# A change to a kernel

A Trainium2 kernel in Tile for eight cores. Each change is traced through the code before it is run; then its result is given, and at the end why.

## The inputs

From the reference program:

~~~python
kernel_name = 'mk_adj_preln_d4_adj_r2_86c03c'
~~~

The reference program's inputs, by name, type and shape, before any split over the cores:

~~~text
x: bfloat16 [4096, 64]
adj: bfloat16 [4096, 4096]
L0_gnn_t: bfloat16 [1]
L1_gnn_weight: bfloat16 [64, 64]
L2_gnn_W: bfloat16 [64, 64]
L2_gnn_b: bfloat16 [64]
L3_gnn_W_gat: bfloat16 [64, 64]
L3_gnn_a_gat: bfloat16 [128, 1]
L3_gnn_w_ih_e: bfloat16 [192, 128]
L3_gnn_w_hh_e: bfloat16 [192, 64]
L3_gnn_b_ih_e: bfloat16 [192]
L3_gnn_b_hh_e: bfloat16 [192]
L3_gnn_w_ih_n: bfloat16 [192, 64]
L3_gnn_w_hh_n: bfloat16 [192, 64]
L3_gnn_b_ih_n: bfloat16 [192]
L3_gnn_b_hh_n: bfloat16 [192]
~~~

## The kernel

This version passes the check below. Lines that stand in the diff are not repeated here, as marked.

~~~python
import concourse.bass as bass
from concourse import mybir
BF = mybir.dt.bfloat16
F32 = mybir.dt.float32
ALU = mybir.AluOpType
ACT = mybir.ActivationFunctionType
EPS = 1e-5
NEG = -9.0e15
ABSENT = 3.0e38
def input_shard_spec():
    ax = ("core_a", "core_b", "hbm")
    return {"adj": (ax, None), "x": (ax, None)}
def kernel(tc, ins, outs):
    nc = tc.nc
    V, S, G, T = nc.vector, nc.scalar, nc.gpsimd, nc.tensor
    adj, x, out = ins["adj"], ins["x"], outs[0]
    with (
        tc.sbuf_pool(name="sb", bufs=1) as sb,
        tc.psum_pool(name="ps", bufs=1) as pp,
    ):
        def bank(i, shape, dt=F32, name="pk"):
            return pp.tile(shape, dt, name=name, tag=f"bank{i}")
        h0g = sb.tile([128, 8, 256], BF, name="h0g")
        h1g = sb.tile([128, 8, 256], BF, name="h1g")
# ... lines 25 to 40 stand in the diff
    adj_v = adj[:, :].rearrange("(p m) c -> p m c", m=4)
    def load_chunk(i):
        hf, r = divmod(i, 8)
        return nc.sync.dma_start(out=nat[hf][:, r], in_=adj_v[:, 2 * hf : 2 * hf + 2, 512 * r : 512 * (r + 1)])
    w1 = sb.tile([128, 64], BF, name="w1")
    w2 = sb.tile([128, 64], BF, name="w2")
    b2 = sb.tile([128, 64], BF, name="b2")
    wg = sb.tile([128, 64], BF, name="wg")
    a12 = sb.tile([64, 2], BF, name="a12")
    wie = sb.tile([96, 2, 128], BF, name="wie")
    whe = sb.tile([96, 2, 64], BF, name="whe")
    win = sb.tile([96, 2, 64], BF, name="win")
# ... lines 53 to 221 stand in the diff
    rH = sb.tile([65, 2, 256], BF, name="rH")
# ... lines 223 to 285 stand in the diff
            T.matmul(acc[0:64, 128 * j : 128 * j + 128], lhsT=h3[:, m, :], rhs=dI[:, i, m, :], start=False, stop=False)
    def signed_product(b0, mats, i, name):
        acc = [bank(b0 + hf, [128, 256], name=f"{name}{hf}") for hf in range(2)]
        for hf in range(2):
            product(acc[hf], mats[hf], pieces(h3g, 0), True, False)
            diag_fix(acc[hf], i, hf)
# ... lines 292 to 312 stand in the diff
    G.tensor_scalar(out=cnt[:, :, 2], in0=cT[:], scalar1=-1.0, scalar2=4096.0, op0=ALU.mult, op1=ALU.add)
    has = sb.tile([128, 4, 3], F32, name="has")
    off = sb.tile([128, 4, 3], F32, name="off")
    ev3 = sb.tile([128, 4, 3], F32, name="ev3")
# ... lines 317 to 405 stand in the diff
~~~

## The check

Each version is built for the chip and then run in the instruction-level simulator with its race detector on. The run must end, and the outputs must be finite and agree with the reference within bounds. A version can fail by a data race, a semaphore race, a deadlock, NaN or inf, wrong values, a read of memory that it has not written, or a refusal by the build. The simulator fills memory that was never written with NaN and refuses most reads of bytes that still belong to an earlier tile. Tile gives a tile its slot at its first write; tiles of one tag take their slots in the order in which the code first writes them, while other ready work may be reordered; a deadlock over slots is found when the kernel is built.

## Change 1, to the kernel above

~~~diff
--- before.py
+++ after.py
@@ -25,16 +25,22 @@
         h2g = [sb.tile([128, 8, 128], BF, name=f"h2g{i}") for i in range(2)]
         h3g = [sb.tile([128, 8, 128], BF, name=f"h3g{i}") for i in range(2)]
         og = [sb.tile([128, 8, 128], BF, name=f"og{i}") for i in range(2)]
-        with tc.collective(
-            replica_groups=[list(range(8))],
-            shared_outs=[t[:] for t in (h0g, h1g, *h2g, *h3g, *og)],
-            sems=8,
-        ) as cc:
+        E = mybir.EngineType
+        with (
+            tc.collective(
+                replica_groups=[list(range(8))],
+                shared_outs=[t[:] for t in (h0g, h1g, *h2g, *h3g, *og)],
+                sems=8,
+            ) as cc,
+            tc.manual_schedule(engines={E.PE, E.DVE, E.Activation, E.Pool, E.SP}),
+        ):
             _body(nc, tc, V, S, G, T, sb, bank, cc, ins, adj, x, out, h0g, h1g, h2g, h3g, og)
 SYNC = mybir.DependencyInfo(mybir.DependencyClass.Sync, mybir.DependencyReason.DATA)
 AX = mybir.AxisListType.X
+EARLY = 8
+ON_ACT = (0, 1, 4, 7, 10, 13)
 def _body(nc, tc, V, S, G, T, sb, bank, cc, ins, adj, x, out, h0g, h1g, h2g, h3g, og):
-    pid = nc.sync.partition_id()
+    lo, hi = slice(0, 64), slice(64, 128)
     x0 = sb.tile([128, 4, 64], BF, name="x0")
     nc.sync.dma_start(out=x0[:], in_=x[:, :].rearrange("(p t) f -> p t f", p=128))
     nat = [sb.tile([128, 8, 2, 512], BF, name=f"nat{i}") for i in range(2)]
@@ -53,169 +59,223 @@
     whn = sb.tile([96, 2, 64], BF, name="whn")
     bia = sb.tile([65, 4, 192], BF, name="bia")
     dg = sb.tile([128, 4], BF, name="dg")
-    EARLY = 6
+    ident = sb.tile([128, 128], BF, name="ident")
+    eps = sb.tile([128, 1], F32, name="eps")
+    ones = sb.tile([128, 512], BF, name="ones")
+    onesf = sb.tile([128, 2], F32, name="onesf")
+    V.memset(ones[:], 1.0)
+    V.memset(eps[:], EPS)
+    V.memset(onesf[:, 0:1], 1.0)
+    V.memset(onesf[:, 1:2], 1.0 / 32)
+    G.memset(ident[:], 1.0)
+    G.affine_select(out=ident[:], in_=ident[:], compare_op=ALU.is_equal, fill=0.0, base=0, pattern=[[-1, 128]], channel_multiplier=1)
+    warm = bank(3, [128, 512], name="warm")
+    for i in range(8):
+        T.matmul(warm[:], lhsT=ones[:, 0:128], rhs=ones[:], start=True, stop=True)
     for c in range(EARLY):
         load_chunk(c)
-    lo, hi = slice(0, 64), slice(64, 128)
     for half in (lo, hi):
         nc.sync.dma_start(out=w1[half, :], in_=ins["L1_gnn_weight"][:, :])
-    late = [load_chunk(c) for c in range(EARLY, 16)]
-    for half in (lo, hi):
-        nc.sync.dma_start(out=w2[half, :], in_=ins["L2_gnn_W"][:, :])
-    nc.sync.dma_start(out=b2[:], in_=ins["L2_gnn_b"][:].partition_broadcast(128))
-    with nc.allow_non_contiguous_dma(reason="diagonal and column vectors"):
-        base = adj[:, :].flatten()[bass.ds(pid * 512, 511 * 4097 + 1)]
-        diag = bass.AP(base.tensor, base.offset, [[4 * 4097, 128], [4097, 4]], runtime_checks=base.runtime_checks)
-        nc.sync.dma_start(out=dg[:], in_=diag)
-        nc.sync.dma_start(out=a12[:], in_=ins["L3_gnn_a_gat"][:, :].rearrange("(i k) o -> k (i o)", i=2))
-    for half in (lo, hi):
-        nc.sync.dma_start(out=wg[half, :], in_=ins["L3_gnn_W_gat"][:, :])
-    for t, n in ((wie, "w_ih_e"), (whe, "w_hh_e"), (win, "w_ih_n"), (whn, "w_hh_n")):
-        nc.sync.dma_start(out=t[:], in_=ins["L3_gnn_" + n][:, :].rearrange("(g r) k -> r g k", r=96))
-    for i, n in enumerate(("b_ih_e", "b_hh_e", "b_ih_n", "b_hh_n")):
-        nc.sync.dma_start(out=bia[64:65, i, :], in_=ins["L3_gnn_" + n][:].unsqueeze(0))
-    ident = sb.tile([128, 128], BF, name="ident")
-    V.memset(ident[:], 1.0)
-    G.affine_select(out=ident[:], in_=ident[:], compare_op=ALU.is_equal, fill=0.0, base=0, pattern=[[-1, 128]], channel_multiplier=1)
-    eps = sb.tile([128, 1], F32, name="eps")
-    V.memset(eps[:], EPS)
-    ones = sb.tile([128, 128], BF, name="ones")
-    V.memset(ones[:], 1.0)
-    onesf = sb.tile([128, 1], F32, name="onesf")
-    V.memset(onesf[:], 1.0)
     xc = sb.tile([128, 4, 64], F32, name="xc")
     mu = sb.tile([128, 4], F32, name="mu")
     def rows(hf):
         return slice(2 * hf, 2 * hf + 2)
-    def norm_relu(tag, hf, dst):
-        sl = rows(hf)
-        junk = sb.tile([128, 2, 64], F32, name="junk" + tag)
-        ssq = sb.tile([128, 2], F32, name="ssq" + tag)
-        sd = sb.tile([128, 2], F32, name="sd" + tag)
-        rstd = sb.tile([128, 2], F32, name="rstd" + tag)
-        for j in range(2):
-            m = 2 * hf + j
-            V.scalar_tensor_tensor(out=junk[:, j, :], in0=xc[:, m, :], scalar=1.0, in1=xc[:, m, :], op0=ALU.mult, op1=ALU.mult, accum_out=ssq[:, j : j + 1])
-        S.activation(out=sd[:], in_=ssq[:], func=ACT.Sqrt, bias=eps[:], scale=1.0 / 64)
-        V.reciprocal(rstd[:], sd[:])
-        return V.scalar_tensor_tensor(out=dst, in0=xc[:, sl, :], scalar=0.0, in1=rstd[:].unsqueeze(2).to_broadcast([128, 2, 64]), op0=ALU.max, op1=ALU.mult)
-    def center(dst, src, total):
-        V.tensor_reduce(out=total, in_=src, axis=AX, op=ALU.add)
-        V.scalar_tensor_tensor(out=dst, in0=total.unsqueeze(2).to_broadcast([128, 2, 64]), scalar=-1.0 / 64, in1=src, op0=ALU.mult, op1=ALU.add)
+    class Norm:
+        def __init__(self, tag, hf):
+            self.hf = hf
+            self.junk = sb.tile([128, 2, 64], F32, name="junk" + tag)
+            self.ssq = sb.tile([128, 2], F32, name="ssq" + tag)
+            self.sd = sb.tile([128, 2], F32, name="sd" + tag)
+            self.rstd = sb.tile([128, 2], F32, name="rstd" + tag)
+        def square(self):
+            for j in range(2):
+                m = 2 * self.hf + j
+                V.scalar_tensor_tensor(out=self.junk[:, j, :], in0=xc[:, m, :], scalar=1.0, in1=xc[:, m, :], op0=ALU.mult, op1=ALU.mult, accum_out=self.ssq[:, j : j + 1])
+        def root(self):
+            S.activation(out=self.sd[:], in_=self.ssq[:], func=ACT.Sqrt, bias=eps[:], scale=1.0 / 64)
+        def scale(self, dst):
+            V.reciprocal(self.rstd[:], self.sd[:])
+            return V.scalar_tensor_tensor(out=dst[:, rows(self.hf), :], in0=xc[:, rows(self.hf), :], scalar=0.0, in1=self.rstd[:].unsqueeze(2).to_broadcast([128, 2, 64]), op0=ALU.max, op1=ALU.mult)
+    def total(dst, src):
+        V.tensor_reduce(out=dst, in_=src, axis=AX, op=ALU.add)
+    def center(dst, src, tot):
+        V.scalar_tensor_tensor(out=dst, in0=tot.unsqueeze(2).to_broadcast([128, 2, 64]), scalar=-1.0 / 64, in1=src, op0=ALU.mult, op1=ALU.add)
     def send(i, dst, src):
         inc = cc.remote_dma_broadcast_einops(dst, src, remote_sem=cc.sems[i], repeat="R p f -> S p R f")
         cc.wait_inc(cc.sems[i], inc, acquire=[dst])
-    h0 = sb.tile([128, 4, 64], BF, name="h0")
-    h1 = sb.tile([128, 4, 64], BF, name="h1")
-    xt = sb.tile([128, 4, 64], F32, name="xt")
-    t0 = sb.tile([128, 4], F32, name="t0")
-    t1 = sb.tile([128, 4], F32, name="t1")
-    for hf in range(2):
-        center(xc[:, rows(hf), :], x0[:, rows(hf), :], t0[:, rows(hf)])
-    for hf in range(2):
-        norm_relu(f"0{hf}", hf, h0[:, rows(hf), :])
-    for hf in range(2):
-        sl = rows(hf)
-        V.scalar_tensor_tensor(out=xt[:, sl, :], in0=h0[:, sl, :], scalar=-0.1, in1=xc[:, sl, :], op0=ALU.mult, op1=ALU.add)
-        center(xc[:, sl, :], xt[:, sl, :], t1[:, sl])
-    for hf in range(2):
-        last = norm_relu(f"1{hf}", hf, h1[:, rows(hf), :])
-    send(0, h1g[:], h1[:].rearrange("p a b -> p (a b)"))
-    tc.add_manual_dep(late[0].ins, last.ins.name, SYNC, reason="the first all-gather goes ahead of the rest of adj")
-    for a, b in zip(late[1:], late[:-1]):
-        tc.add_manual_dep(a.ins, b.ins.name, mybir.DependencyInfo(mybir.DependencyClass.NoSync, mybir.DependencyReason.DATA), reason="load order")
-    G.tensor_tensor(out=mu[:], in0=t0[:], in1=t1[:], op=ALU.add)
-    G.tensor_scalar(out=mu[:], in0=mu[:], scalar1=1.0 / 64, scalar2=None, op0=ALU.mult)
-    def tiles(hg, rs=range(8), ts=range(4)):
-        return [(r, t, hg[:].rearrange("p r (t f) -> p r t f", f=64)[:, r, t, :]) for r in rs for t in ts]
+    def flat(t, hf):
+        return t[:, rows(hf), :].rearrange("p a b -> p (a b)")
+    def tiles(hg, rs):
+        return [(r, t, hg[:, r, 64 * t : 64 * t + 64]) for r in rs for t in range(4)]
     def pieces(hg, pc):
         return [(r, 2 * pc + t2, hg[pc][:, r, 64 * t2 : 64 * t2 + 64]) for r in range(8) for t2 in range(2)]
     aT = [sb.tile([128, 8, 4, 256], BF, name=f"aT{i}") for i in range(2)]
     mP = [sb.tile([128, 8, 4, 256], BF, name=f"mP{i}") for i in range(2)]
+    low = sb.tile([128, 16], F32, name="low")
+    rneg = sb.tile([128, 1024], BF, name="rneg")
     def product(acc, mat, hs, first, last):
         n = len(hs)
         for i, (r, t, h) in enumerate(hs):
             g = i % 2
             T.matmul(acc[64 * g : 64 * g + 64, :], lhsT=h, rhs=mat[:, r, t, :], start=first and i < 2, stop=last and i >= n - 2)
+    pts = {}
+    def transpose(c):
+        hf, r = divmod(c, 8)
+        pt = pts[c] = bank(4 + c % 3, [128, 4, 2, 128], BF, name="pt")
+        for t in range(4):
+            for j in range(2):
+                T.transpose(pt[:, t, j, :], nat[hf][:, r, j, bass.ds(t, 128, step=4)], ident[:])
+    def evacuate(c):
+        hf, r = divmod(c, 8)
+        dst = aT[hf][:, r].rearrange("p t (m q) -> p t m q", m=2)
+        if c in ON_ACT:
+            S.copy(dst, pts[c][:])
+        else:
+            V.tensor_scalar(out=dst, in0=pts[c][:], scalar1=1.0, scalar2=3.4e38, op0=ALU.mult, op1=ALU.min, accum_out=low[:, c : c + 1])
+    def negatives(c):
+        hf, r = divmod(c, 8)
+        S.activation(out=rneg[:], in_=aT[hf][:, r].rearrange("p a b -> p (a b)"), func=ACT.Relu, scale=-1.0, accum_out=low[:, c : c + 1])
+    def mask(c, n=1):
+        hf, r = divmod(c, 8)
+        V.tensor_scalar(out=mP[hf][:, r : r + n], in0=aT[hf][:, r : r + n], scalar1=0.0, scalar2=None, op0=ALU.is_gt)
     def centered(w, name):
         wc = sb.tile([128, 65], BF, name=name)
         mn = sb.tile([128, 1], F32, name=name + "m")
         V.tensor_reduce(out=mn[:], in_=w[:], axis=AX, op=ALU.add)
-        G.tensor_scalar(out=mn[:], in0=mn[:], scalar1=1.0 / 64, scalar2=None, op0=ALU.mult)
-        G.tensor_scalar(out=wc[:, 0:64], in0=w[:], scalar1=mn[:], scalar2=None, op0=ALU.subtract)
-        G.tensor_copy(wc[:, 64:65], mn[:])
+        V.tensor_scalar(out=mn[:], in0=mn[:], scalar1=1.0 / 64, scalar2=None, op0=ALU.mult)
+        V.tensor_scalar(out=wc[:, 0:64], in0=w[:], scalar1=mn[:], scalar2=None, op0=ALU.subtract)
+        V.tensor_copy(wc[:, 64:65], mn[:])
         return wc
+    class Dense:
+        def __init__(self, tag, hf, yps, wc, dst):
+            self.hf, self.yps, self.wc, self.dst = hf, yps, wc, dst
+            self.ys = sb.tile([128, 256], BF, name="ys" + tag)
+            self.n = Norm(tag, hf)
+        def copy(self):
+            V.tensor_copy(self.ys[:], self.yps[:])
+        def multiply(self):
+            self.z = bank(7, [128, 2, 65], name="z")
+            for j in range(2):
+                T.matmul(self.z[:, j, :], lhsT=self.ys[:, 128 * j : 128 * j + 128], rhs=self.wc[:], start=True, stop=True)
+        def add(self):
+            sl = rows(self.hf)
+            V.tensor_tensor(out=xc[:, sl, :], in0=xc[:, sl, :], in1=self.z[:, :, 0:64], op=ALU.add)
+            self.n.square()
+            V.tensor_tensor(out=mu[:, sl], in0=mu[:, sl], in1=self.z[:, :, 64], op=ALU.add)
+        def finish(self):
+            self.n.root()
+            return self.n.scale(self.dst)
+    h0 = sb.tile([128, 4, 64], BF, name="h0")
+    h1 = sb.tile([128, 4, 64], BF, name="h1")
+    h2 = sb.tile([128, 4, 64], BF, name="h2")
+    h3 = sb.tile([128, 4, 64], BF, name="h3")
+    xt = sb.tile([128, 4, 64], F32, name="xt")
+    t0 = sb.tile([128, 4], F32, name="t0")
+    t1 = sb.tile([128, 4], F32, name="t1")
+    n0 = [Norm(f"0{hf}", hf) for hf in range(2)]
+    n1 = [Norm(f"1{hf}", hf) for hf in range(2)]
+    for hf in range(2):
+        total(t0[:, rows(hf)], x0[:, rows(hf), :])
+    for hf in range(2):
+        center(xc[:, rows(hf), :], x0[:, rows(hf), :], t0[:, rows(hf)])
+    for hf in range(2):
+        n0[hf].square()
+        n0[hf].root()
+    for hf in range(2):
+        sl = rows(hf)
+        n0[hf].scale(h0)
+        V.scalar_tensor_tensor(out=xt[:, sl, :], in0=h0[:, sl, :], scalar=-0.1, in1=xc[:, sl, :], op0=ALU.mult, op1=ALU.add)
+    for hf in range(2):
+        total(t1[:, rows(hf)], xt[:, rows(hf), :])
+    for hf in range(2):
+        center(xc[:, rows(hf), :], xt[:, rows(hf), :], t1[:, rows(hf)])
+    transpose(0)
+    evacuate(0)
+    for hf in range(2):
+        n1[hf].square()
+    for hf in range(2):
+        n1[hf].root()
+    for hf in range(2):
+        last = n1[hf].scale(h1)
+    V.tensor_tensor(out=mu[:], in0=t0[:], in1=t1[:], op=ALU.add)
+    V.tensor_scalar(out=mu[:], in0=mu[:], scalar1=1.0 / 64, scalar2=1.0, op0=ALU.mult, op1=ALU.add)
+    send(0, h1g[:], h1[:].rearrange("p a b -> p (a b)"))
+    late = [load_chunk(c) for c in range(EARLY, 16)]
+    tc.add_manual_dep(late[0].ins, last.ins.name, SYNC, reason="the first all-gather goes ahead of the rest of adj")
+    for half in (lo, hi):
+        nc.sync.dma_start(out=w2[half, :], in_=ins["L2_gnn_W"][:, :])
+        nc.sync.dma_start(out=wg[half, :], in_=ins["L3_gnn_W_gat"][:, :])
+    nc.sync.dma_start(out=b2[:], in_=ins["L2_gnn_b"][:].partition_broadcast(128))
+    for t, n in ((wie, "w_ih_e"), (whe, "w_hh_e"), (win, "w_ih_n"), (whn, "w_hh_n")):
+        nc.sync.dma_start(out=t[:], in_=ins["L3_gnn_" + n][:, :].rearrange("(g r) k -> r g k", r=96))
+    for i, n in enumerate(("b_ih_e", "b_hh_e", "b_ih_n", "b_hh_n")):
+        nc.sync.dma_start(out=bia[64:65, i, :], in_=ins["L3_gnn_" + n][:].unsqueeze(0))
+    pid = nc.sync.partition_id()
+    with nc.allow_non_contiguous_dma(reason="diagonal and column vectors"):
+        nc.sync.dma_start(out=a12[:], in_=ins["L3_gnn_a_gat"][:, :].rearrange("(i k) o -> k (i o)", i=2))
+        base = adj[:, :].flatten()[bass.ds(pid * 512, 511 * 4097 + 1)]
+        diag = bass.AP(base.tensor, base.offset, [[4 * 4097, 128], [4097, 4]], runtime_checks=base.runtime_checks)
+        nc.sync.dma_start(out=dg[:], in_=diag)
+    y1 = [bank(hf, [128, 256], name=f"y1{hf}") for hf in range(2)]
+    transpose(1)
+    evacuate(1)
+    transpose(2)
+    evacuate(2)
+    transpose(3)
+    negatives(0)
+    evacuate(3)
+    transpose(4)
+    evacuate(4)
+    mask(0, 2)
+    transpose(5)
+    evacuate(5)
     w1c = centered(w1, "w1c")
-    def dense_half(tag, hf, yps, wc, hdst):
-        ys = sb.tile([128, 256], BF, name="ys" + tag)
-        V.tensor_copy(ys[:], yps[:])
-        z = bank(6 + hf, [128, 2, 65], name="z")
-        for j in range(2):
-            T.matmul(z[:, j, :], lhsT=ys[:, 128 * j : 128 * j + 128], rhs=wc[:], start=True, stop=True)
-        sl = rows(hf)
-        V.tensor_tensor(out=xc[:, sl, :], in0=xc[:, sl, :], in1=z[:, :, 0:64], op=ALU.add)
-        norm_relu(tag, hf, hdst)
-        V.tensor_tensor(out=mu[:, sl], in0=mu[:, sl], in1=z[:, :, 64], op=ALU.add)
-    h2 = sb.tile([128, 4, 64], BF, name="h2")
-    y1 = [bank(hf, [128, 256], name=f"y1{hf}") for hf in range(2)]
-    for hf in range(2):
-        for r in range(8):
-            pt = bank(4 + r % 2, [128, 4, 2, 128], BF, name="pt")
-            for t in range(4):
-                for j in range(2):
-                    T.transpose(pt[:, t, j, :], nat[hf][:, r, j, bass.ds(t, 128, step=4)], ident[:])
-            dst = aT[hf][:, r].rearrange("p t (m q) -> p t m q", m=2)
-            if r % 8 in (1, 3, 5):
-                S.copy(dst, pt[:])
-            else:
-                V.tensor_copy(dst, pt[:])
-        for r in range(8):
+    transpose(6)
+    negatives(1)
+    evacuate(6)
+    mask(2, 2)
+    transpose(7)
+    evacuate(7)
+    negatives(4)
+    d1 = [Dense(f"2{hf}", hf, y1[hf], w1c, h2) for hf in range(2)]
+    def step(c, prods, hf):
+        transpose(c)
+        evacuate(c)
+        for r in prods:
             product(y1[hf], aT[hf], tiles(h1g, [r]), r == 0, r == 7)
-        dense_half(f"2{hf}", hf, y1[hf], w1c, h2[:, rows(hf), :])
-        send(1 + hf, h2g[hf][:], h2[:, rows(hf), :].rearrange("p a b -> p (a b)"))
+    step(8, (0, 1, 2), 0)
+    step(9, (3, 4, 5), 0)
+    step(10, (6, 7), 0)
+    negatives(7)
+    d1[0].copy()
+    step(11, (0, 1), 1)
+    d1[0].multiply()
+    step(12, (2, 3), 1)
+    d1[0].add()
+    mask(4)
+    d1[0].finish()
+    send(1, h2g[0][:], flat(h2, 0))
+    send(7, h0g[:], h0[:].rearrange("p a b -> p (a b)"))
+    step(13, (4,), 1)
+    step(14, (5,), 1)
+    step(15, (6, 7), 1)
+    d1[1].copy()
+    d1[1].multiply()
+    d1[1].add()
     w2c = centered(w2, "w2c")
+    d1[1].finish()
+    send(2, h2g[1][:], flat(h2, 1))
+    y2 = [bank(2 + hf, [128, 256], name=f"y2{hf}") for hf in range(2)]
+    d2_ = [Dense(f"3{hf}", hf, y2[hf], w2c, h3) for hf in range(2)]
+    for hf in range(2):
+        product(y2[hf], aT[hf], pieces(h2g, 0), True, False)
+    negatives(10)
     bm = sb.tile([128, 1], F32, name="bm")
-    V.tensor_reduce(out=bm[:], in_=b2[:], axis=AX, op=ALU.add)
-    G.tensor_scalar(out=bm[:], in0=bm[:], scalar1=1.0 / 64, scalar2=None, op0=ALU.mult)
     bc = sb.tile([128, 64], F32, name="bc")
-    G.tensor_scalar(out=bc[:], in0=b2[:], scalar1=bm[:], scalar2=None, op0=ALU.subtract)
-    for hf in range(2):
-        G.tensor_tensor(out=xc[:, rows(hf), :], in0=xc[:, rows(hf), :], in1=bc[:].unsqueeze(1).to_broadcast([128, 2, 64]), op=ALU.add)
-    send(7, h0g[:], h0[:].rearrange("p a b -> p (a b)"))
-    h3 = sb.tile([128, 4, 64], BF, name="h3")
-    y2 = [bank(2 + hf, [128, 256], name=f"y2{hf}") for hf in range(2)]
-    for hf in range(2):
-        product(y2[hf], aT[hf], pieces(h2g, 0), True, False)
-    for hf in range(2):
-        product(y2[hf], aT[hf], pieces(h2g, 1), False, True)
-        dense_half(f"3{hf}", hf, y2[hf], w2c, h3[:, rows(hf), :])
-        send(3 + hf, h3g[hf][:], h3[:, rows(hf), :].rearrange("p a b -> p (a b)"))
-    sgn = sb.tile([128, 4, 512], BF, name="sgn")
-    cS = sb.tile([128, 4, 2], F32, name="cS")
-    for hf in range(2):
-        for j in range(2):
-            for q in range(2):
-                S.activation(out=sgn[:], in_=nat[hf][:, 4 * q : 4 * q + 4, j, :], func=ACT.Sign, accum_out=cS[:, 2 * hf + j, q : q + 1])
-    tP = sb.tile([128, 2, 4], F32, name="tP")
-    for hf in range(2):
-        for q in range(4):
-            V.tensor_scalar(out=mP[hf][:, 2 * q : 2 * q + 2], in0=aT[hf][:, 2 * q : 2 * q + 2], scalar1=0.0, scalar2=0.0, op0=ALU.is_gt, op1=ALU.add, accum_out=tP[:, hf, q : q + 1])
-    tot = sb.tile([128, 3], F32, name="tot")
-    V.tensor_reduce(out=tot[:, 0:1], in_=tP[:].rearrange("p a b -> p (a b)"), axis=AX, op=ALU.add)
-    V.tensor_reduce(out=tot[:, 1:2], in_=cS[:].rearrange("p a b -> p (a b)"), axis=AX, op=ALU.add)
-    V.tensor_tensor(out=tot[:, 2:3], in0=tot[:, 0:1], in1=tot[:, 1:2], op=ALU.subtract)
-    pf = bank(4, [1, 1], name="pf")
-    T.matmul(pf[:], lhsT=tot[:, 2:3], rhs=onesf[:], start=True, stop=True)
-    flag = sb.tile([1, 1], mybir.dt.int32, name="flag")
-    V.tensor_copy(flag[:], pf[:])
-    y0 = bank(5, [128, 4, 64], name="y0")
-    for m in range(4):
-        for i, (r, t, h) in enumerate(tiles(h0g)):
-            T.matmul(y0[:, m, :], lhsT=aT[m // 2][:, r, t, 128 * (m % 2) : 128 * (m % 2) + 128], rhs=h, start=i == 0, stop=i == 31)
-    s0 = sb.tile([128, 4], F32, name="s0")
-    junk0 = sb.tile([128, 4, 64], F32, name="junk0")
-    for m in range(4):
-        V.scalar_tensor_tensor(out=junk0[:, m, :], in0=y0[:, m, :], scalar=-0.01, in1=h0[:, m, :], op0=ALU.mult, op1=ALU.mult, accum_out=s0[:, m : m + 1])
+    total(bm[:], b2[:])
+    V.tensor_scalar(out=bm[:], in0=bm[:], scalar1=1.0 / 64, scalar2=None, op0=ALU.mult)
+    V.tensor_scalar(out=bc[:], in0=b2[:], scalar1=bm[:], scalar2=None, op0=ALU.subtract)
+    V.tensor_tensor(out=xc[:], in0=xc[:], in1=bc[:].unsqueeze(1).to_broadcast([128, 4, 64]), op=ALU.add)
     rP = sb.tile([128, 194], BF, name="rP")
     rM = sb.tile([128, 194], BF, name="rM")
     wcat = sb.tile([128, 192], BF, name="wcat")
@@ -223,63 +283,114 @@
     winT = sb.tile([64, 192], BF, name="winT")
     wgT = sb.tile([64, 128], BF, name="wgT")
     wid = sb.tile([96, 2, 2, 2, 64], BF, name="wid")
-    for d in range(2):
-        G.tensor_copy(wid[:, :, :, d, :], wie[:].rearrange("p g (i k) -> p g i k", i=2))
-    for i, rX in enumerate((rP, rM)):
-        ptw = bank(4, [128, 192], BF, name="ptw")
-        for g in range(2):
-            T.transpose(ptw[:, 96 * g : 96 * g + 96], wid[:, g, i].rearrange("p d k -> p (d k)"), ident[0:96, 0:96])
-        S.copy(rX[:, 0:192], ptw[:])
-    ptw = bank(4, [64, 192], BF, name="ptw2")
-    for g in range(2):
-        T.transpose(ptw[:, 96 * g : 96 * g + 96], win[:, g, :], ident[0:96, 0:96])
-    S.copy(winT[:], ptw[:])
-    ptw = bank(4, [64, 128], BF, name="ptw3")
-    T.transpose(ptw[:], wg[:], ident[:])
-    S.copy(wgT[:], ptw[:])
-    G.memset(rH[:], 0.0)
-    for i, w in enumerate((whe, whn)):
-        ptw = bank(4, [64, 192], BF, name="ptw4")
-        for g in range(2):
-            T.transpose(ptw[:, 96 * g : 96 * g + 96], w[:, g, :], ident[0:96, 0:96])
-        S.copy(rH[0:64, i, 0:128], ptw[:, 0:128])
-        S.mul(rH[0:64, i, 192:256], ptw[:, 128:192], 0.5)
+    G.memset(rH[:, :, 128:192], 0.0)
+    for i in range(2):
         G.tensor_tensor(out=rH[64:65, i, 0:128], in0=bia[64:65, 2 * i, 0:128], in1=bia[64:65, 2 * i + 1, 0:128], op=ALU.add)
         G.tensor_copy(rH[64:65, i, 128:192], bia[64:65, 2 * i, 128:192])
         G.tensor_scalar(out=rH[64:65, i, 192:256], in0=bia[64:65, 2 * i + 1, 128:192], scalar1=0.5, scalar2=None, op0=ALU.mult)
-    pw = bank(4, [128, 194], name="pw")
-    T.matmul(pw[:, 0:192], lhsT=wgT[:], rhs=winT[:], start=True, stop=True)
-    T.matmul(pw[:, 192:194], lhsT=wgT[:], rhs=a12[:], start=True, stop=True)
-    S.copy(wcat[:], pw[:, 0:192])
-    S.copy(rP[:, 192:194], pw[:, 192:194])
-    G.tensor_copy(rM[:, 192:193], rP[:, 193:194])
-    G.tensor_copy(rM[:, 193:194], rP[:, 192:193])
+    for d in range(2):
+        V.tensor_copy(wid[:, :, :, d, :], wie[:].rearrange("p g (i k) -> p g i k", i=2))
+    mask(5, 3)
+    pw1 = bank(4, [128, 2, 192], BF, name="pw1")
+    for i in range(2):
+        for g in range(2):
+            T.transpose(pw1[:, i, 96 * g : 96 * g + 96], wid[:, g, i].rearrange("p d k -> p (d k)"), ident[0:96, 0:96])
+    pw2 = bank(5, [64, 4, 192], BF, name="pw2")
+    for i, w in enumerate((win, whe, whn)):
+        for g in range(2):
+            T.transpose(pw2[:, i, 96 * g : 96 * g + 96], w[:, g, :], ident[0:96, 0:96])
+    T.transpose(pw2[:, 3, 0:128], wg[:], ident[:])
+    S.copy(winT[:], pw2[:, 0, :])
+    S.copy(wgT[:], pw2[:, 3, 0:128])
+    S.copy(rP[:, 0:192], pw1[:, 0, :])
+    S.copy(rM[:, 0:192], pw1[:, 1, :])
+    S.copy(rH[0:64, :, 0:128], pw2[:, 1:3, 0:128])
+    S.mul(rH[0:64, :, 192:256], pw2[:, 1:3, 128:192], 0.5)
+    negatives(13)
+    pc = [bank(b, [128, 512], name=f"pc{b}") for b in (6, 0)]
+    def count(hf, g0=0):
+        i = 0
+        for r in range(8):
+            for u in range(2):
+                g = i % 4
+                T.matmul(pc[hf][32 * g : 32 * g + 32, :], lhsT=ones[:, 0:32], rhs=mP[hf][:, r, 2 * u : 2 * u + 2, :].rearrange("p a b -> p (a b)"), start=i < 4, stop=i >= 12, tile_position=(0, 32 * g))
+                i += 1
+    count(0)
+    for hf in range(2):
+        product(y2[hf], aT[hf], pieces(h2g, 1), False, True)
+        d2_[hf].copy()
+        d2_[hf].multiply()
+    for hf in range(2):
+        d2_[hf].add()
+    for hf in range(2):
+        d2_[hf].finish()
+        send(3 + hf, h3g[hf][:], flat(h3, hf))
+    tiny = sb.tile([1, 1], F32, name="tiny")
+    S.activation(out=tiny[:], in_=eps[0:1, :], func=ACT.Tanh)
+    for r in (0, 2, 4, 6):
+        mask(8 + r, 2)
+    pw3 = bank(4, [128, 194], name="pw3")
+    T.matmul(pw3[:, 0:192], lhsT=wgT[:], rhs=winT[:], start=True, stop=True)
+    T.matmul(pw3[:, 192:194], lhsT=wgT[:], rhs=a12[:], start=True, stop=True)
+    S.copy(wcat[:], pw3[:, 0:192])
+    S.copy(rP[:, 192:194], pw3[:, 192:194])
+    S.copy(rM[:, 192:193], pw3[:, 193:194])
+    S.copy(rM[:, 193:194], pw3[:, 192:193])
+    fl = sb.tile([128, 3], F32, name="fl")
+    V.memset(fl[:], 0.0)
+    for c in range(16):
+        if c in ON_ACT:
+            V.tensor_scalar(out=low[:, c : c + 1], in0=low[:, c : c + 1], scalar1=-1.0, scalar2=None, op0=ALU.mult)
+    V.tensor_reduce(out=fl[:, 0:1], in_=low[:], axis=AX, op=ALU.min)
+    V.tensor_scalar(out=fl[:, 1:2], in0=fl[:, 0:1], scalar1=0.0, scalar2=None, op0=ALU.is_lt)
+    pf = bank(7, [1, 1], name="pf")
+    T.matmul(pf[:], lhsT=fl[:, 1:2], rhs=onesf[:, 0:1], start=True, stop=True)
+    flag = sb.tile([1, 1], mybir.dt.int32, name="flag")
+    V.tensor_copy(flag[:], pf[:])
     dgf = sb.tile([128, 4], F32, name="dgf")
+    dS = [sb.tile([128, 4], F32, name=f"dS{i}") for i in range(4)]
+    d2 = sb.tile([128, 4], F32, name="d2")
     G.tensor_copy(dgf[:], dg[:])
-    dS = [sb.tile([128, 4], F32, name=f"dS{i}") for i in range(4)]
     G.tensor_scalar(out=dS[0][:], in0=dgf[:], scalar1=0.0, scalar2=-1.0, op0=ALU.is_gt, op1=ALU.mult)
     G.tensor_scalar(out=dS[1][:], in0=dgf[:], scalar1=-1.0, scalar2=None, op0=ALU.mult)
     G.tensor_scalar(out=dS[2][:], in0=dgf[:], scalar1=0.0, scalar2=-1.0, op0=ALU.is_lt, op1=ALU.mult)
     G.tensor_scalar(out=dS[3][:], in0=dgf[:], scalar1=0.0, scalar2=-1.0, op0=ALU.min, op1=ALU.mult)
+    G.tensor_scalar(out=d2[:], in0=dgf[:], scalar1=0.5, scalar2=None, op0=ALU.mult)
     dI = sb.tile([128, 4, 4, 128], BF, name="dI")
-    for i in range(4):
+    def diag_matrix(i):
         for m in range(4):
-            G.tensor_scalar(out=dI[:, i, m, :], in0=ident[:], scalar1=dS[i][:, m : m + 1], scalar2=None, op0=ALU.mult)
-    G.tensor_tensor(out=mu[:], in0=mu[:], in1=s0[:], op=ALU.add)
-    G.tensor_scalar(out=mu[:], in0=mu[:], scalar1=bm[:], scalar2=1.0, op0=ALU.add, op1=ALU.add)
-    d2 = sb.tile([128, 4], F32, name="d2")
-    G.tensor_scalar(out=d2[:], in0=dgf[:], scalar1=0.5, scalar2=None, op0=ALU.mult)
-    xres = sb.tile([128, 4, 64], F32, name="xres")
-    d2h = sb.tile([128, 4, 64], F32, name="d2h")
-    G.tensor_tensor(out=xres[:], in0=xc[:], in1=mu[:].unsqueeze(2).to_broadcast([128, 4, 64]), op=ALU.add)
-    G.tensor_tensor(out=d2h[:], in0=h3[:], in1=d2[:].unsqueeze(2).to_broadcast([128, 4, 64]), op=ALU.mult)
-    G.tensor_tensor(out=xres[:], in0=xres[:], in1=d2h[:], op=ALU.add)
-    G.tensor_tensor(out=xres[:], in0=xres[:], in1=d2h[:], op=ALU.add)
+            V.tensor_scalar(out=dI[:, i, m, :], in0=ident[:], scalar1=dS[i][:, m : m + 1], scalar2=None, op0=ALU.mult)
+    for i in range(2):
+        diag_matrix(i)
     mtS = [sb.tile([128, 256], BF, name=f"mtS{i}") for i in range(2)]
     ntS = [sb.tile([128, 256], BF, name=f"ntS{i}") for i in range(2)]
     cN = sb.tile([128, 4], F32, name="cN")
     for t in (*mtS, *ntS, cN):
-        G.memset(t[:], 0.0)
+        V.memset(t[:], 0.0)
+    h3T = sb.tile([64, 512], BF, name="h3T")
+    pth = bank(5, [64, 512], BF, name="pth")
+    for m in range(4):
+        T.transpose(pth[:, 128 * m : 128 * m + 128], h3[:, m, :], ident[:])
+    S.copy(h3T[:], pth[:])
+    count(1)
+    cps = sb.tile([128, 2, 512], F32, name="cps")
+    for hf in range(2):
+        S.copy(cps[:, hf, :], pc[hf][:])
+    y0 = bank(5, [128, 4, 64], name="y0")
+    for m in range(4):
+        for i, (r, t, h) in enumerate(tiles(h0g, range(8))):
+            T.matmul(y0[:, m, :], lhsT=aT[m // 2][:, r, t, 128 * (m % 2) : 128 * (m % 2) + 128], rhs=h, start=i == 0, stop=i == 31)
+    s0 = sb.tile([128, 4], F32, name="s0")
+    junk0 = sb.tile([128, 4, 64], F32, name="junk0")
+    for m in range(4):
+        V.scalar_tensor_tensor(out=junk0[:, m, :], in0=y0[:, m, :], scalar=-0.01, in1=h0[:, m, :], op0=ALU.mult, op1=ALU.mult, accum_out=s0[:, m : m + 1])
+    pn = bank(7, [128, 4], name="pn")
+    for m in range(4):
+        for u in range(2):
+            o = 256 * u + 128 * (m % 2)
+            T.matmul(pn[:, m : m + 1], lhsT=cps[:, m // 2, o : o + 128], rhs=onesf[:, 1:2], start=u == 0, stop=u == 1)
+    cT = sb.tile([128, 4], F32, name="cT")
+    V.tensor_copy(cT[:], pn[:])
     def diag_fix(acc, i, hf):
         for j in range(2):
             m = 2 * hf + j
@@ -292,21 +403,19 @@
         for hf in range(2):
             product(acc[hf], mats[hf], pieces(h3g, 1), False, True)
         return acc
-    neg = nc.values_load(flag[:], min_val=0, max_val=1 << 22)
+    neg = nc.values_load(flag[:], min_val=0, max_val=128)
     mX = [sb.tile([128, 8, 4, 256], BF, name=f"mX{i}") for i in range(2)]
     with tc.If(neg > 0):
         for m in range(4):
             V.tensor_scalar(out=mX[0][:, 0:4].rearrange("p a b c -> p (a b c)").rearrange("p (a c) -> p a c", a=8), in0=nat[m // 2][:, :, m % 2, :], scalar1=0.0, scalar2=0.0, op0=ALU.is_lt, op1=ALU.add, accum_out=cN[:, m : m + 1])
         for op, i, dst, b0 in ((ALU.is_lt, 2, mtS, 0), (ALU.min, 3, ntS, 2)):
+            diag_matrix(i)
             for hf in range(2):
                 V.tensor_scalar(out=mX[hf][:], in0=aT[hf][:], scalar1=0.0, scalar2=None, op0=op)
             acc = signed_product(b0, mX, i, f"neg{i}")
             for hf in range(2):
                 V.tensor_copy(dst[hf][:], acc[hf][:])
     cnt = sb.tile([128, 4, 3], F32, name="cnt")
-    cT = sb.tile([128, 4], F32, name="cT")
-    G.tensor_tensor(out=cT[:], in0=cS[:, :, 0], in1=cS[:, :, 1], op=ALU.add)
-    G.tensor_tensor(out=cT[:], in0=cT[:], in1=cN[:], op=ALU.add)
     G.tensor_tensor(out=cnt[:, :, 0], in0=cT[:], in1=dS[0][:], op=ALU.add)
     G.tensor_tensor(out=cnt[:, :, 1], in0=cN[:], in1=dS[2][:], op=ALU.add)
     G.tensor_tensor(out=cT[:], in0=cnt[:, :, 0], in1=cnt[:, :, 1], op=ALU.add)
@@ -317,89 +426,131 @@
     G.tensor_scalar(out=has[:], in0=cnt[:], scalar1=0.0, scalar2=None, op0=ALU.is_gt)
     G.tensor_scalar(out=off[:], in0=has[:], scalar1=-1.0, scalar2=ABSENT, op0=ALU.add, op1=ALU.mult)
     G.memset(ev3[:], NEG)
-    h3T = sb.tile([64, 512], BF, name="h3T")
-    pth = bank(4, [64, 512], BF, name="pth")
-    for m in range(4):
-        T.transpose(pth[:, 128 * m : 128 * m + 128], h3[:, m, :], ident[:])
-    V.tensor_copy(h3T[:], pth[:])
+    xres = sb.tile([128, 4, 64], F32, name="xres")
+    d2h = sb.tile([128, 4, 64], F32, name="d2h")
+    G.tensor_tensor(out=d2h[:], in0=h3[:], in1=d2[:].unsqueeze(2).to_broadcast([128, 4, 64]), op=ALU.mult)
+    G.tensor_tensor(out=mu[:], in0=mu[:], in1=s0[:], op=ALU.add)
+    G.tensor_scalar(out=mu[:], in0=mu[:], scalar1=bm[:], scalar2=None, op0=ALU.add)
+    G.tensor_tensor(out=xres[:], in0=xc[:], in1=mu[:].unsqueeze(2).to_broadcast([128, 4, 64]), op=ALU.add)
+    G.tensor_tensor(out=xres[:], in0=xres[:], in1=d2h[:], op=ALU.add)
+    G.tensor_tensor(out=xres[:], in0=xres[:], in1=d2h[:], op=ALU.add)
+    gE = [bank(4 + hf, [128, 2, 256], name=f"gE{hf}") for hf in range(2)]
+    gN = [bank(6 + hf, [128, 2, 256], name=f"gN{hf}") for hf in range(2)]
+    def open_gates(g, i, hf):
+        T.matmul(g[:], lhsT=ones[64:65, 0:128], rhs=rH[64:65, i, :].unsqueeze(1).to_broadcast([1, 2, 256]), start=True, stop=False)
+        for j in range(2):
+            m = 2 * hf + j
+            T.matmul(g[:, j, :], lhsT=h3T[:, 128 * m : 128 * m + 128], rhs=rH[0:64, i, :], start=False, stop=False)
     aP = signed_product(0, mP, 0, "aP")
     pS = [sb.tile([128, 256], BF, name=f"pS{hf}") for hf in range(2)]
     for hf in range(2):
         V.tensor_copy(pS[hf][:], aP[hf][:])
-    gE = [bank(4 + hf, [128, 2, 256], name=f"gE{hf}") for hf in range(2)]
-    gN = [bank(6 + hf, [128, 2, 256], name=f"gN{hf}") for hf in range(2)]
+    aA = [bank(2 + hf, [128, 256], name=f"aA{hf}") for hf in range(2)]
+    product(aA[0], aT[0], pieces(h3g, 0), True, False)
+    diag_fix(aA[0], 1, 0)
     pe = bank(0, [128, 4, 2], name="pe")
-    def bias(g, i):
-        T.matmul(g[:], lhsT=ones[64:65, :], rhs=rH[64:65, i, :].unsqueeze(1).to_broadcast([1, 2, 256]), start=True, stop=False)
-    for hf in range(2):
-        bias(gE[hf], 0)
-        bias(gN[hf], 1)
+    for hf in range(2):
         for j in range(2):
             m = 2 * hf + j
             q = slice(128 * j, 128 * j + 128)
-            lh = h3T[:, 128 * m : 128 * m + 128]
-            T.matmul(gE[hf][:, j, :], lhsT=lh, rhs=rH[0:64, 0, :], start=False, stop=False)
+            T.matmul(pe[:, m, :], lhsT=pS[hf][:, q], rhs=rP[:, 192:194], start=True, stop=False)
+            T.matmul(pe[:, m, :], lhsT=mtS[hf][:, q], rhs=rM[:, 192:194], start=False, stop=True)
+    for hf in range(2):
+        open_gates(gE[hf], 0, hf)
+        open_gates(gN[hf], 1, hf)
+        for j in range(2):
+            q = slice(128 * j, 128 * j + 128)
             T.matmul(gE[hf][:, j, 0:192], lhsT=pS[hf][:, q], rhs=rP[:, 0:192], start=False, stop=False)
             T.matmul(gE[hf][:, j, 0:192], lhsT=mtS[hf][:, q], rhs=rM[:, 0:192], start=False, stop=j == 1)
-            T.matmul(pe[:, m, :], lhsT=pS[hf][:, q], rhs=rP[:, 192:194], start=True, stop=False)
-            T.matmul(pe[:, m, :], lhsT=mtS[hf][:, q], rhs=rM[:, 192:194], start=False, stop=True)
+    product(aA[1], aT[1], pieces(h3g, 0), True, False)
+    diag_fix(aA[1], 1, 1)
+    product(aA[0], aT[0], pieces(h3g, 1), False, True)
+    class Cell:
+        def __init__(self, g, hf, acc, tag, eng):
+            self.g, self.sl, self.acc, self.eng = g, rows(hf), acc, eng
+            self.tr, self.tz, self.nn, self.za, self.zb = (sb.tile([128, 2, 64], F32, name=n + tag) for n in ("tr", "tz", "nn", "za", "zb"))
+        def gates(self):
+            S.activation(out=self.tr[:], in_=self.g[:, :, 0:64], func=ACT.Tanh, scale=0.5)
+            S.activation(out=self.tz[:], in_=self.g[:, :, 64:128], func=ACT.Tanh, scale=0.5)
+        def new1(self):
+            V.scalar_tensor_tensor(out=self.nn[:], in0=self.tr[:], scalar=1.0, in1=self.g[:, :, 192:256], op0=ALU.add, op1=ALU.mult)
+        def new2(self):
+            V.tensor_tensor(out=self.nn[:], in0=self.nn[:], in1=self.g[:, :, 128:192], op=ALU.add)
+        def new3(self):
+            S.activation(out=self.nn[:], in_=self.nn[:], func=ACT.Tanh)
+        def mix(self):
+            e = self.eng
+            e.tensor_scalar(out=self.za[:], in0=self.tz[:], scalar1=1.0, scalar2=None, op0=ALU.subtract)
+            e.tensor_tensor(out=self.za[:], in0=self.za[:], in1=d2[:, self.sl].unsqueeze(2).to_broadcast([128, 2, 64]), op=ALU.mult)
+            e.tensor_tensor(out=self.zb[:], in0=self.tz[:], in1=d2h[:, self.sl, :], op=ALU.mult)
+            e.tensor_tensor(out=self.zb[:], in0=self.zb[:], in1=xres[:, self.sl, :], op=ALU.add)
+        def mix_dve(self):
+            V.scalar_tensor_tensor(out=self.za[:], in0=self.tz[:], scalar=1.0, in1=d2[:, self.sl].unsqueeze(2).to_broadcast([128, 2, 64]), op0=ALU.subtract, op1=ALU.mult)
+            V.tensor_tensor(out=self.zb[:], in0=self.tz[:], in1=d2h[:, self.sl, :], op=ALU.mult)
+            V.tensor_tensor(out=self.zb[:], in0=self.zb[:], in1=xres[:, self.sl, :], op=ALU.add)
+        def final(self):
+            e = self.eng
+            e.tensor_tensor(out=self.nn[:], in0=self.nn[:], in1=self.za[:], op=ALU.mult)
+            e.tensor_tensor(out=self.acc, in0=self.zb[:], in1=self.nn[:], op=ALU.subtract)
+    ob = sb.tile([128, 4, 64], BF, name="ob")
+    ce = [Cell(gE[hf], hf, xres[:, rows(hf), :], f"e{hf}", G) for hf in range(2)]
+    cn = [Cell(gN[hf], hf, ob[:, rows(hf), :], f"n{hf}", V) for hf in range(2)]
     esb = sb.tile([128, 4, 2], F32, name="esb")
+    mx = sb.tile([128, 4], F32, name="mx")
     V.tensor_copy(esb[:], pe[:])
     V.scalar_tensor_tensor(out=ev3[:, :, 0:2], in0=esb[:], scalar=0.2, in1=esb[:], op0=ALU.mult, op1=ALU.max)
     V.tensor_tensor(out=ev3[:], in0=ev3[:], in1=has[:], op=ALU.mult)
     V.tensor_tensor(out=ev3[:], in0=ev3[:], in1=off[:], op=ALU.add)
-    mx = sb.tile([128, 4], F32, name="mx")
     V.tensor_reduce(out=mx[:], in_=ev3[:], axis=AX, op=ALU.max)
     V.tensor_tensor(out=ev3[:], in0=ev3[:], in1=mx[:].unsqueeze(2).to_broadcast([128, 4, 3]), op=ALU.subtract)
     S.activation(out=ev3[:], in_=ev3[:], func=ACT.Exp)
+    ce[0].gates()
+    ce[1].gates()
     zz = sb.tile([128, 4, 3], F32, name="zz")
+    zs = sb.tile([128, 4], F32, name="zs")
+    pq = sb.tile([128, 4, 2], F32, name="pq")
     V.tensor_tensor(out=zz[:], in0=ev3[:], in1=cnt[:], op=ALU.mult)
-    zs = sb.tile([128, 4], F32, name="zs")
     V.tensor_reduce(out=zs[:], in_=zz[:], axis=AX, op=ALU.add)
     V.reciprocal(zs[:], zs[:])
-    pq = sb.tile([128, 4, 2], F32, name="pq")
     V.tensor_tensor(out=pq[:], in0=ev3[:, :, 0:2], in1=zs[:].unsqueeze(2).to_broadcast([128, 4, 2]), op=ALU.mult)
-    V.tensor_tensor(out=pq[:, :, 1], in0=pq[:, :, 1], in1=pq[:, :, 0], op=ALU.subtract)
     pd = sb.tile([128, 2, 4, 128], BF, name="pd")
     pB = sb.tile([128, 2, 512], F32, name="pB")
-    for i in range(2):
-        pb = bank(i, [128, 512], name=f"pb{i}")
+    pb = [bank(i, [128, 512], name=f"pb{i}") for i in range(2)]
+    def spread(i):
         for m in range(4):
             V.tensor_scalar(out=pd[:, i, m, :], in0=ident[:], scalar1=pq[:, m, i : i + 1], scalar2=None, op0=ALU.mult)
-            T.matmul(pb[:, 128 * m : 128 * m + 128], lhsT=ones[:], rhs=pd[:, i, m, :], start=True, stop=True)
-        S.copy(pB[:, i, :], pb[:])
-    aA = signed_product(2, aT, 1, "aA")
+        T.matmul(pb[i][:], lhsT=ones[:, 0:128], rhs=pd[:, i].rearrange("p a b -> p (a b)"), start=True, stop=True)
+    product(aA[1], aT[1], pieces(h3g, 1)[:8], False, False)
+    spread(0)
+    S.copy(pB[:, 0, :], pb[0][:])
+    product(aA[1], aT[1], pieces(h3g, 1)[8:], False, True)
+    V.tensor_tensor(out=pq[:, :, 1], in0=pq[:, :, 1], in1=pq[:, :, 0], op=ALU.subtract)
+    spread(1)
+    S.copy(pB[:, 1, :], pb[1][:])
+    for hf in range(2):
+        ce[hf].new1()
+        ce[hf].new2()
+        ce[hf].new3()
+    for hf in range(2):
+        ce[hf].mix()
+        ce[hf].final()
+    uS = [sb.tile([128, 256], BF, name=f"uS{hf}") for hf in range(2)]
     for hf in range(2):
         V.tensor_tensor(out=ntS[hf][:], in0=ntS[hf][:], in1=pB[:, 1, 256 * hf : 256 * hf + 256], op=ALU.mult)
+        V.tensor_tensor(out=uS[hf][:], in0=aA[hf][:], in1=pB[:, 0, 256 * hf : 256 * hf + 256], op=ALU.mult)
         for j in range(2):
-            m = 2 * hf + j
-            T.matmul(gN[hf][:, j, :], lhsT=h3T[:, 128 * m : 128 * m + 128], rhs=rH[0:64, 1, :], start=False, stop=False)
-            T.matmul(gN[hf][:, j, 0:192], lhsT=ntS[hf][:, 128 * j : 128 * j + 128], rhs=wcat[:], start=False, stop=False)
-    ob = sb.tile([128, 4, 64], BF, name="ob")
-    def cell(g, hf, acc, tag):
-        sl = rows(hf)
-        tr = sb.tile([128, 2, 64], F32, name="tr" + tag)
-        tz = sb.tile([128, 2, 64], F32, name="tz" + tag)
-        nn = sb.tile([128, 2, 64], F32, name="nn" + tag)
-        za = sb.tile([128, 2, 64], F32, name="za" + tag)
-        zb = sb.tile([128, 2, 64], F32, name="zb" + tag)
-        S.activation(out=tr[:], in_=g[:, :, 0:64], func=ACT.Tanh, scale=0.5)
-        S.activation(out=tz[:], in_=g[:, :, 64:128], func=ACT.Tanh, scale=0.5)
-        V.scalar_tensor_tensor(out=nn[:], in0=tr[:], scalar=1.0, in1=g[:, :, 192:256], op0=ALU.add, op1=ALU.mult)
-        V.tensor_tensor(out=nn[:], in0=nn[:], in1=g[:, :, 128:192], op=ALU.add)
-        S.activation(out=nn[:], in_=nn[:], func=ACT.Tanh)
-        V.scalar_tensor_tensor(out=za[:], in0=tz[:], scalar=1.0, in1=d2[:, sl].unsqueeze(2).to_broadcast([128, 2, 64]), op0=ALU.subtract, op1=ALU.mult)
-        V.tensor_tensor(out=zb[:], in0=tz[:], in1=d2h[:, sl, :], op=ALU.mult)
-        V.tensor_tensor(out=zb[:], in0=zb[:], in1=xres[:, sl, :], op=ALU.add)
-        V.tensor_tensor(out=nn[:], in0=nn[:], in1=za[:], op=ALU.mult)
-        V.tensor_tensor(out=acc, in0=zb[:], in1=nn[:], op=ALU.subtract)
-    for hf in range(2):
-        cell(gE[hf], hf, xres[:, rows(hf), :], f"e{hf}")
-    for hf in range(2):
-        uS = sb.tile([128, 256], BF, name=f"uS{hf}")
-        V.tensor_tensor(out=uS[:], in0=aA[hf][:], in1=pB[:, 0, 256 * hf : 256 * hf + 256], op=ALU.mult)
+            q = slice(128 * j, 128 * j + 128)
+            T.matmul(gN[hf][:, j, 0:192], lhsT=ntS[hf][:, q], rhs=wcat[:], start=False, stop=False)
         for j in range(2):
-            T.matmul(gN[hf][:, j, 0:192], lhsT=uS[:, 128 * j : 128 * j + 128], rhs=wcat[:], start=False, stop=j == 1)
-        cell(gN[hf], hf, ob[:, rows(hf), :], f"n{hf}")
-        send(5 + hf, og[hf][:], ob[:, rows(hf), :].rearrange("p a b -> p (a b)"))
+            q = slice(128 * j, 128 * j + 128)
+            T.matmul(gN[hf][:, j, 0:192], lhsT=uS[hf][:, q], rhs=wcat[:], start=False, stop=j == 1)
+    for hf in range(2):
+        c = cn[hf]
+        c.gates()
+        c.new1()
+        c.new2()
+        c.new3()
+        c.mix_dve()
+        c.final()
+        send(5 + hf, og[hf][:], flat(ob, hf))
         nc.sync.dma_start(out=out[:, :].rearrange("(r p u t) f -> u p r (t f)", r=8, p=128, u=2)[hf], in_=og[hf][:])
~~~

### Trace

1. Hunks in order.
 - The kernel head adds `tc.manual_schedule(...)` for five engines, and sets `EARLY = 8` and `ON_ACT`.
 - Setup moves memsets, widens `ones` to 512 columns, and adds a second column 1/32 to `onesf` and a `warm` tile in bank 3.
 - Classes `Norm` and `Dense` split the old helpers. z moves to bank 7 only, and pt rotates over banks 4, 5, 6.
 - `evacuate`, `negatives` and `low` replace the sign counting. `mask` is spread out.
 - Weight transposes go to `pw1` (4) and `pw2` (5), the weight products to `pw3` (4). Counts go to `pc` (banks 6 and 0), then `cps`, then `pn` (7).
 - `diag_matrix` moves to VectorE, partly inside the If. The tail is reordered, with `Cell` partly on GpSimd.

2. Does a fixed order per engine form a cycle over bank slots? In code order each wait points backwards, unless a tile is first written before the previous holder's last read is coded.
 - pt: `transpose(c)` needs `evacuate(c-3)`. Transpose 3 (bank 4) follows evacuate 0, transpose 8 (bank 6) follows evacuate 5, and transpose 15 (bank 4) follows evacuate 12. All are backward.
 - z in layer 2: `d1[0].add()` precedes `d1[1].multiply()`. Backward.
 - z in layer 3: both `d2_[hf].multiply()` calls precede `d2_[0].add()`. This one points forward and needs the next step.

3. PE runs product 0, multiply 0, product 1, multiply 1. VectorE runs copy 0, copy 1, add 0, add 1. Multiply 1 waits for add 0 to free bank 7. Add 0 needs multiply 0 and, by queue order, copy 1. Copy 1 needs product 1, which PE issues before multiply 1. PE stalls while VectorE proceeds, so there is no cycle. `self.z` is held per object, so add 0 reads its own tile.

4. Remaining banks.
 - Bank 3: `warm` has no reader, then `y2[1]`.
 - Bank 4: pt 15, `pw1`, `pw3`, `gE[0]`.
 - Bank 5: pt 13, `pw2`, `pth`, `y0`, `gE[1]`.
 - Bank 6: pt 14, `pc[0]`, `gN[0]`.
 - Bank 7: z, `pf`, `pn`, `gN[1]`.
 - Bank 0: `y1[0]`, `pc[1]`, the branch's acc, `aP[0]`, `pe`, `pb[0]`.
 - Bank 1: `y1[1]`, acc, `aP[1]`, `pb[1]`.
 - Banks 2 and 3: y2, acc, aA.

 Each later first write stands after the earlier reader: `cps` copies before the gates, `esb` before `pb[0]`. No cycle here either.

5. Are the products fed in time? `step(8,(0,1,2),0)` uses chunks 0 to 2. `step(11,(0,1),1)` uses chunks 8 and 9. `step(13,(4,),1)` uses chunk 12, just evacuated in the preceding step. `step(15,(6,7),1)` uses 14 and 15, and its `evacuate(15)` is coded first. `r == 0` starts and `r == 7` stops each hf. The split aA[1] call `[:8]` and `[8:]` keeps parity because 8 is even, and passes first=False.

6. Is `low` fully written? ON_ACT chunks 0, 1, 4, 7, 10, 13 each have a `negatives` call. The other ten write `low` in `evacuate`. ScalarE columns hold sum relu(-x), negated later. VectorE columns use op1 min with `accum_out`. The removed code used `op1=ALU.add, accum_out` as a sum, so op1 is the reducing operation and min gives the chunk's minimum. The 3.4e38 clamp is below the fp32 maximum. `is_lt` 0 then flags either kind, and pf is at most 128, matching `max_val=128`.

7. The counts. i = 2r+u with g = i%4: i=0 goes to partitions 0:32 with start, i=5 to 32:64, i=15 to 96:128 with stop. Could one group's start clear another's bits? The Trainium skill's PSUM page puts the cleared region at bank × written quadrant, and each g owns one quadrant. It also allows different column tiles in one bank, and all have row position 0. Each quadrant holds 32 equal rows. `pn` sums 128 rows times 1/32 and adds columns o=0 and 256 for even m, 128 and 384 for odd m. That is the positive count, equal to the old sum of signs plus cN. The pn columns close one group before the next starts.

8. Are masks complete before `count`? mask(0,2), (2,2), (4), (5,3) cover mP[0] before `count(0)`. Chunks 8 to 15 in pairs cover mP[1] before `count(1)`.

9. rH written everywhere? Rows 0:64 get columns 0:128 and 192:256 from pw2, and 128:192 from the memset. Row 64 gets all three ranges from GpSimd. pw2[:,3,128:192] is unwritten and unread. `dI` for i=2,3 is written inside the If by `diag_matrix(i)` and used only there. i=0,1 are written outside it.

10. Operands. GpSimd in `mix` and `final` touches tz, za, zb, nn, d2, d2h, xres, all SBUF. PSUM gate reads stay in `new1` and `new2` on VectorE with one PSUM input, and on ScalarE. pw3 column swaps are on ScalarE. `cps` and `onesf` are both F32.

11. Values. mu gains 1.0 early and loses it from the later `tensor_scalar`. bc is added to all of xc after `d1[1].finish()` and before `d2_` adds. pq column 1 is reduced by column 0 before `spread(1)`, after column 0 is used. cn's `mix_dve` reads xres after ce's `final`.

12. Transfers. Chunks 0 to 7 do not depend on h1. `late[0]` waits on `last`, which needs only x0 work and chunk 0. Each send uses its own semaphore, 0 to 7, once, and no core's send needs data of a later exchange. Where `wait_inc` sits is not printed.

13. Space. Growth is cps 4096 + rneg 2048 + ones 768, less sgn 4096. The sum in bytes:
 - The g buffers 20480, nat 32768, and aT, mP, mX 98304 give 151552.
 - x0, weights, bia, ident, ones, xc bring 157696.
 - Norm junk 4096, rneg 2048, low 64, h 2048, xt 1024, wc 320, ys 2048, bc 256 bring 169600.
 - rP, rM, wcat, rH, winT, wgT, wid bring 173504.
 - dI, mtS/ntS, h3T, cps, junk0 bring 185792.
 - cnt to ev3 256, xres and d2h 2048, pS 1024, cells 10240, ob 512, pd 2048, pB 4096, uS 1024 bring 207040.
 - About 52 units of 32 bytes for small tiles give roughly 208700.

 The SBUF page's usable space is about 208 KiB, or about 212,800. It fits by about 4 KiB with 32-byte padding. A coarser rounding of the small tiles could remove that margin.

14. No fault was found. The riskiest new access is `d2_[1].multiply()` into bank 7 before `d2_[0].add()` is coded. It closes because `d2_[hf].copy()` for hf=1 precedes add 0 on VectorE and waits only on PE's earlier product. The remaining doubts are the SBUF margin and the builder's handling of that forward release. The forecast is a pass.

Verdict before the run: it passes the check (chance of passing: 82 in 100).

### Result

The version passed the check.

## Why change 1 passed

A near version read memory that it had not written, or went out of bounds:

~~~text
concourse.bass_interp.WorkerFailure: Worker process crashed during simulation: 1 (exit code 1), 2 (exit code 1), 3 (exit code 1), 4 (exit code 1), 5 (exit code 1), 6 (exit code 1), 7 (exit code 1), 8 (exit code 1)
Worker 1 raised RuntimeError: Attempt to read data for sbuf tensor mu_158 (id: 33) accessed memory that's uninitialized
(The other workers' errors are in this exception's `raised`, and on stderr.)
~~~

From that version to this one:

~~~diff
--- before.py
+++ after.py
@@ -198,4 +198,6 @@
     for hf in range(2):
         last = n1[hf].scale(h1)
+    V.tensor_tensor(out=mu[:], in0=t0[:], in1=t1[:], op=ALU.add)
+    V.tensor_scalar(out=mu[:], in0=mu[:], scalar1=1.0 / 64, scalar2=1.0, op0=ALU.mult, op1=ALU.add)
     send(0, h1g[:], h1[:].rearrange("p a b -> p (a b)"))
     late = [load_chunk(c) for c in range(EARLY, 16)]
@@ -429,7 +431,4 @@
     G.tensor_tensor(out=d2h[:], in0=h3[:], in1=d2[:].unsqueeze(2).to_broadcast([128, 4, 64]), op=ALU.mult)
     G.tensor_tensor(out=mu[:], in0=mu[:], in1=s0[:], op=ALU.add)
-    V.tensor_tensor(out=t0[:], in0=t0[:], in1=t1[:], op=ALU.add)
-    V.tensor_scalar(out=t0[:], in0=t0[:], scalar1=1.0 / 64, scalar2=1.0, op0=ALU.mult, op1=ALU.add)
-    G.tensor_tensor(out=mu[:], in0=mu[:], in1=t0[:], op=ALU.add)
     G.tensor_scalar(out=mu[:], in0=mu[:], scalar1=bm[:], scalar2=None, op0=ALU.add)
     G.tensor_tensor(out=xres[:], in0=xc[:], in1=mu[:].unsqueeze(2).to_broadcast([128, 4, 64]), op=ALU.add)
~~~

The easiest break was the first write of `mu`. `Dense.add` adds in place: `V.tensor_tensor(out=mu[:, sl], in0=mu[:, sl], in1=self.z[:, :, 64], op=ALU.add)`, so `mu` must hold data before `d1[0].add()`. The change removes the two GpSimd lines that filled it and writes `V.tensor_tensor(out=mu[:], in0=t0[:], in1=t1[:], op=ALU.add)` and a scaling line, both before `send(0, ...)`. They cover all four columns, and `t0` and `t1` are complete by then. Writer and both layers' adds are VectorE instructions in that order, and Tile tracks the dependency.

The near version formed that sum in `t0` near the end and added it to `mu` on GpSimd. Nothing had filled `mu` when the first `add` read it; its message, "sbuf tensor mu_158 ... uninitialized", names the tensor, and `d1[0].add()` is the likely reader. The rule, that a read of never-written memory such as this one is refused, comes from the stated check and the message.

The later `G.tensor_scalar` adds only `bm`, since the 1.0 now enters with the early write, so it counts once.

The other sharp place, bank 7 in layer 3's dense step, holds because VectorE reaches `d2_[0].add()` without needing `d2_[1].multiply()`.

The trace in hindsight. Right outcome, but the decisive risk was only brushed. Step 11 says "mu gains 1.0 early" and checks the value; no step asks whether `mu` is written before `Dense.add` reads it, and step 14 ranks the bank 7 release highest instead. Step 12 is false in "Where `wait_inc` sits is not printed": `send` prints `cc.wait_inc(cc.sems[i], inc, acquire=[dst])` directly after the broadcast, so reads of each gathered buffer wait for its count. Step 13 recounts correctly: 207040 bytes plus 52 units of 32 gives 208704, leaving about 4,100 below about 212,800. The pass settles both doubts of step 14, the space and the slot order, for the builder; nothing about a chip run follows.

To carry over. When a change moves or splits the initial write of an accumulator that is updated in place, find its first in-place read and check that a write covering those columns comes earlier, before checking the sum's value.
